# A change to a kernel

A Trainium2 kernel in raw Bass for eight cores. Each change is traced through the code before it is run; then its result is given, and at the end why.

## The inputs

From the reference program:

~~~python
kernel_name = 'mk_seq_postln_d1_jaxref_r4_e8eba2'
~~~

The reference program's inputs, by name, type and shape, before any split over the cores:

~~~text
L0_attn_x: float32 [1, 4096, 512]
L0_attn_Wq: float32 [512, 512]
L0_attn_Wk: float32 [512, 512]
L0_attn_Wv: float32 [512, 512]
L0_attn_Wg: float32 [512, 512]
L0_attn_Wp: float32 [512, 512]
L0_ffn_W_up: float32 [2048, 512]
L0_ffn_W_gate: float32 [2048, 512]
L0_ffn_W_down: float32 [512, 2048]
~~~

## The kernel

This version passes the check below. Parts that the changes do not touch are left out, as marked.

~~~python
from contextlib import ExitStack
import numpy as np
import concourse.bass as bass
import concourse.mybir as mybir
from concourse.alu_op_type import AluOpType as ALU
ACT = mybir.ActivationFunctionType
AX = mybir.AxisListType
F32 = mybir.dt.float32
F32R = mybir.dt.float32r
F16 = mybir.dt.float16
F8 = mybir.dt.float8e4
P = 128
CORES = 8
TOKENS, D, E = 4096, 512, 2048
KT = D // P
ET = E // P
OWN = TOKENS // CORES
TT = OWN // P
PREFIX = (TOKENS - OWN) // P
BLOCK_OF_CORE = (7, 5, 2, 0, 6, 4, 3, 1)
FIRST = 4
PAIRS = (PREFIX - FIRST) // 2
HALF = D // 2
X_SLOTS = 2
KV_SLOTS = 4
T_SLOTS = 4
PIECE = 1024
MATS = 3
PER_MAT = D * E // (P * PIECE)
PIECES = MATS * PER_MAT
# ... lines 31 to 37 stand in the diff
LAST_PARTS = [slice(0, D - P), slice(D - P, D)]
ROW_SCALE = 64.0
H_SCALE = 8.0
RMS_EPS = float(np.finfo(np.float32).eps)
LN_EPS = 1e-5
NORM_FLOOR = 1e-30
QUANT_EPS = 1e-8
V_, K_ = range(2)
UP, GATE = range(2)
PARTS = ((0, 0), (0, 1), (1, 0))
EARLY = [("fv", t) for t in range(FIRST)] + [("fk", t) for t in range(FIRST)]
PLAIN = [(kind, c) for c in range(FIRST, FIRST + 2) for kind in ("pk", "pv")]
OWNED = [(kind, m) for kind in ("k", "v", "q", "g", "s") for m in range(4)]
FULL = EARLY + PLAIN + OWNED
# ... lines 52 to 59 left out
ORDER_FULL = {use: n + 1 for n, use in enumerate(FULL)}
# ... lines 61 to 67 left out
PRODUCTS = ("P1", "P2", "P6", "P7", "P5", "P3", "P4")
A11, A12, A22, S1, S2, S3, S4 = range(7)
T1, T2, T3, T4 = range(4)
# ... lines 71 to 82 left out
    return use[0] in ("k", "q", "g")
# ... lines 84 to 102 left out
def coded(t):
    return CODE_ORDER.index(t) + 1
# ... lines 105 to 116 left out
def build(nc, x_first, x_rows, x_pairs, x_own_t, x_own_rows, w_vk, w_late, w_ffn, out):
    ctx = ExitStack()
    def sem(name):
        return ctx.enter_context(nc.semaphore(name))
    def sb(name, shape, dt, where=ctx):
        return where.enter_context(nc.sbuf_tensor(name, shape, dt))
    def overlay(*lives):
        made = []
        for n, life in enumerate(lives):
            stack = ctx if n == len(lives) - 1 else ExitStack()
            made.append([sb(*buffer, stack) for buffer in life])
            if stack is not ctx:
                stack.close()
        return made
    causal = sb("causal", [P, P], F32)
    ident = sb("ident", [P, P], F32)
    ones = sb("ones", [P, P], F32)
    warm = sb("warm", [P, 1], F32)
    minus_half = sb("minus_half", [P, FIRST], F32)
    minus_one = sb("minus_one", [P, 2], F32)
    norm = sb("norm", [P, PREFIX], F32R)
    rest = sb("rest", [P, PREFIX], F32)
    ident_r = sb("ident_r", [P, P], F32R)
    ssq = sb("ssq", [P, PREFIX], F32)
    rms = sb("rms", [P, PREFIX], F32)
    ssq_own = sb("ssq_own", [P, TT], F32)
    rms_own = sb("rms_own", [P, TT], F32)
    asum = sb("asum", [P, PIECES], F32)
    msum = sb("msum", [P, MATS], F32)
    msum_all = sb("msum_all", [P, MATS], F32)
    scale = sb("scale", [P, MATS], F32)
    thr = sb("thr", [P, MATS], F32)
    nthr = sb("nthr", [P, MATS], F32)
    ffn_scale = sb("ffn_scale", [P, 6], F32)
    stats = sb("stats", [P, TT, 6], F32)
    ln = sb("ln", [P, TT, 2], F32)
    rstd = sb("rstd", [P, TT], F32)
    shift = sb("shift", [P, TT], F32)
    stats2 = sb("stats2", [P, TT + 1, 6], F32)
    ln2 = sb("ln2", [P, TT, 2], F32)
    rstd2 = sb("rstd2", [P, TT], F32)
    (raw_vk, raw_first), (_, stage_e), (codes,) = overlay(
# ... lines 159 to 165 stand in the diff
        [("w_t_high", [P, 4, 2, D], F32), ("t_raw", [P, 4, 2, D], F32)],
        [("w_t", [P, 2, 4, 2, D], F32R)],
        [("w_q", [P, 2, KT, D], F32R), ("w_g", [P, 2, KT, D], F32R)],
        [("kv", [P, 2, KT, D], F32R)],
        [("hT", [P, 2, ET, OWN], F16)])
    (rows,), (late,) = overlay(
        [("rows", [P, X_SLOTS, 2, D], F32)],
        [("late", [P, LATE_SLOTS, 2, D], F32)])
# ... lines 174 to 184 stand in the diff
        [("x_early", [P, 2, KT, FIRST * P], F32R)],
        [("x_odd_rest", [P, 10, HALF], F32), ("odd_raw", [P, 4, HALF], F32)],
        [("x_odd", [P, 2, 7, HALF], F32R), ("stage_s", [P, PIECE], F32)],
        [("gate_place", [P, KT, OWN], F32), ("stage_c", [P, 2, PIECE], F32)],
        [("gateT", [P, KT, OWN], F32), ("sT", [P, 2, (4 + 3 + 2 + 1) * P], F32R)])
    (u32, y32, yT, silu_u, h32), (kT, v_own), (kv_parts,) = overlay(
        [("u32", [P, TT, D], F32), ("y32", [P, TT, D], F32), ("yT", [P, 2, KT, OWN], F16), ("silu_u", [P, 2, OWN], F32),
# ... lines 192 to 198 stand in the diff
    below = sb("below", [P, PIECE], F16)
# ... lines 200 to 205 stand in the diff
        return x_odd if q % 2 else x_even
    def combined_raw(q):
        return odd_raw if q % 2 else even_raw
    def slot_of_piece(s):
        if s < RESIDENT:
            return stage_r[:, s, :]
        if s < STREAM:
            return stage_e[:, (s - RESIDENT + 2) % SPARE, :]
        if s == STREAM:
            return stage_s[:]
        return stage_d[:] if s == STREAM + 3 else stage_c[:, s - STREAM - 1, :]
    def bank(use):
        kind, n = use
        if kind == "fk":
            return state[n]
        if kind == "fv":
            return work[n]
        if use in PLAIN:
            return work[PLAIN.index(use)]
        return work[(ORDER_OWN[use] + 3) % 4]
    bank_x, bank_z = work[0], work[2]
    def bank_y(q):
        return work[1] if q % 2 else work[3]
    def norm_bank(q):
        return bank_y(q)
    def slot32(use):
        return t32[:, (ORDER_SPLIT[use] - 1) % T_SLOTS, :]
    def columns(use):
        return OWN - P * use[1] if use[0] == "s" else D
    def parts_of(use, part):
# ... lines 236 to 242 left out
        if kind == "s":
            return score_parts(n, part)
        return kv_parts[:, n % KV_SLOTS, kind in ("fv", "pv"), part, :]
    def score_parts(j, part):
        first = sum(OWN - P * i for i in range(j))
        return sT[:, part, first:first + OWN - P * j]
    warm_ready, ones_ready, consts_ready, fill_done = (sem(n) for n in ("warm_ready", "ones_ready", "consts_ready", "fill_done"))
    first_loaded = [sem(f"first_loaded{k}") for k in range(KT)]
    vk_loaded = [[sem(f"vk_loaded{k}_{n}") for n in range(2)] for k in range(KT)]
    x_loaded = [sem(f"x_loaded{s}") for s in range(X_SLOTS)]
    rows_loaded = [sem(f"rows_loaded{s}") for s in range(X_SLOTS)]
    piece_loaded = [sem(f"piece_loaded{s}") for s in range(STREAM + 4)]
    traw_ready, thi_ready, tlo_ready = sem("traw_ready"), sem("thi_ready"), sem("tlo_ready")
    norm_ready, rest_ready, norms_spread, inverse_ready, ident_ready = (sem(n) for n in ("norm_ready", "rest_ready", "norms_spread", "inverse_ready", "ident_ready"))
    x_scaled, combined = sem("x_scaled"), sem("combined")
    product_done, snapshot_taken, quarter_added, quarter_silu = (
        sem(n) for n in ("product_done", "snapshot_taken", "quarter_added", "quarter_silu"))
    late_loaded = [sem(f"late_loaded{s}") for s in range(LATE_SLOTS)]
    rows_own_loaded = sem("rows_own_loaded")
    firsthi_ready, firstlo_ready = sem("firsthi_ready"), sem("firstlo_ready")
    whi_ready, wlo_ready, latehi_ready, latelo_ready = (sem(n) for n in ("whi_ready", "wlo_ready", "latehi_ready", "latelo_ready"))
    ssq_own_ready, ms_own_ready, rms_own_ready, row_spread, rms_row_ready = (
        sem(n) for n in ("ssq_own_ready", "ms_own_ready", "rms_own_ready", "row_spread", "rms_row_ready"))
    bank_full, bank_read, bank_scaled, function_done = (sem(n) for n in ("bank_full", "bank_read", "bank_scaled", "function_done"))
    masked, hi_ready, lo_ready = sem("masked"), sem("hi_ready"), sem("lo_ready")
    ssq_ready, rms_eps_ready, rms_ready = sem("ssq_ready"), sem("rms_eps_ready"), sem("rms_ready")
    xhi_ready, xlo_ready = sem("xhi_ready"), sem("xlo_ready")
    chunk_done, state_done = sem("chunk_done"), sem("state_done")
    abs_done, msum_ready, msum_all_ready, thr_ready = (sem(n) for n in ("abs_done", "msum_ready", "msum_all_ready", "thr_ready"))
    small, scales_ready = sem("small"), sem("scales_ready")
    below_ready, piece_coded = sem("below_ready"), sem("piece_coded")
    kvhi_ready, kvlo_ready = sem("kvhi_ready"), sem("kvlo_ready")
    o_done, gated, oghi_ready, oglo_ready = (sem(n) for n in ("o_done", "gated", "oghi_ready", "oglo_ready"))
# ... lines 276 to 281 stand in the diff
        sem(n) for n in ("z_ready", "stats2_ready", "mean2_ready", "centred", "var2_ready", "rstd2_ready"))
    out_ready, last_half_ready, out_stored = sem("out_ready"), sem("last_half_ready"), sem("out_stored")
    def wait_bank_read(engine, use):
        if use[0] == "n":
            engine.wait_ge(rms_row_ready, 1)
        elif scaled(use):
            engine.wait_ge(bank_scaled, ORDER_COLUMNS[use])
        else:
            engine.wait_ge(bank_read, ORDER_ROWS[use])
    def wait_rows(engine, n):
        engine.wait_ge(rows_loaded[n % X_SLOTS], 16 * (n // X_SLOTS + 1))
# ... lines 293 to 298 left out
    block = ctx.enter_context(nc.Block())
    @block.sync
    def _(sp):
# ... lines 302 to 309 left out
        def load_piece(n):
            t, slot = LOADS[n]
            if earlier_in_slot(n):
                before = earlier_in_slot(n)[-1]
                old = LOADS[before][0]
                if last_load(old) == before:
                    sp.wait_ge(piece_coded, coded(old))
# ... lines 317 to 342 left out
        sp.wait_ge(bank_full, len(EARLY))
# ... lines 344 to 362 left out
        sp.wait_ge(product_done, product(PAIRS - 1, "P4"))
# ... lines 364 to 374 left out
        for tt in range(TT - 1):
            sp.wait_ge(out_ready, tt + 1)
            sp.dma_start(out[tt], y32[:, tt, :]).then_inc(out_stored, 16)
        for done, half in zip(((out_ready, TT), (last_half_ready, 1)), LAST_PARTS):
# ... lines 379 to 382 left out
    def _(pe):
        def passes(dst, lhs, rhs, start, stop):
            for n, (a, b) in enumerate(PARTS):
                mm = pe.matmul(dst, lhs(a), rhs(b), start=start and n == 0, stop=stop and n == 2, skip_group_check=True)
# ... lines 387 to 399 left out
        def early(kind, n, k, parts):
            for t in range(FIRST):
                for a, b in parts:
                    mm = pe.matmul(bank((kind, t))[:], x_early[:, a, k, t * P:(t + 1) * P], w_kv[:, n, b, k, :],
# ... lines 404 to 406 left out
        def project(kind, n, c):
            pe.wait_ge(bank_read, ORDER_ROWS["fv", PLAIN.index((kind, c))])
            for k in range(KT):
                tile = k if c == FIRST else KT + (k + 2) % KT
                block, first = tile // 2, tile % 2 * P
                mm = passes(bank((kind, c))[:], lambda a: x_even[:, a, block, first:first + P],
                            lambda b: w_kv[:, n, b, k, :], k == 0, k == KT - 1)
            mm.then_inc(bank_full, 1)
        def multiply(q, dst, block, other, start=True):
            for k in range(2):
                mm = passes(dst[:], lambda a: x_parts(q)[:, a, block, k * P:(k + 1) * P], lambda b: other(b, k), start and k == 0, k == 1)
# ... lines 418 to 424 left out
        def spread_norms(q):
# ... lines 426 to 433 left out
            for n, c in enumerate(chunks_of(q)):
                mm = pe.matmul(norm_bank(q)[:, n * P:(n + 1) * P], norm[:, c:c + 1].broadcast_to((P, P)), ident_r[:], start=n == 0,
                               stop=True, skip_group_check=True)
            mm.then_inc(norms_spread, 1)
        def add_to_state(c, tiles=range(KT)):
# ... lines 439 to 441 left out
            for t in tiles:
                mm = passes(state[t][:], lambda a: kv_parts[:, c % KV_SLOTS, 0, a, t * P:(t + 1) * P],
# ... lines 444 to 481 left out
        def own_transposed(kind, weight, m, needed=None):
            free_bank((kind, m))
            for k in range(KT):
                if needed is not None and m == 0:
                    pe.wait_ge(latelo_ready, needed + k // 2 + 1)
                mm = passes(bank((kind, m))[:], lambda a: weight[:, a, k, m * P:(m + 1) * P], lambda b: x_own[:, b, k, :],
                            k == 0, k == KT - 1)
            mm.then_inc(bank_full, 1)
        def own_v(t):
            free_bank(("v", t))
            for k in range(KT):
                mm = passes(bank(("v", t))[:], lambda a: x_own[:, a, k, t * P:(t + 1) * P], lambda b: w_kv[:, V_, b, k, :],
                            k == 0, k == KT - 1)
            mm.then_inc(bank_full, 1)
        def scores(j):
            free_bank(("s", j))
            for m in range(KT):
                if j == 0:
                    pe.wait_ge(lo_ready, ORDER_SPLIT["q", m])
                mm = passes(bank(("s", j))[:, 0:OWN - P * j], lambda a: kT[:, a, m, j * P:(j + 1) * P],
# ... lines 502 to 506 left out
        def own_values(m):
            for j in range(TT):
                if m == 0:
                    pe.wait_ge(lo_ready, ORDER_SPLIT["s", j])
                mm = passes(state[m][:, j * P:OWN], lambda a: v_own[:, j, a, m * P:(m + 1) * P],
# ... lines 512 to 514 left out
        for _ in range(WARM_UP):
# ... lines 516 to 542 left out
        for t in range(TT):
            mm = pe.matmul(bank(("n", 0))[:, t * P:(t + 1) * P], rms_own[:, t:t + 1].broadcast_to((P, P)), ident[:], start=t == 0,
                           stop=True, skip_group_check=True)
        mm.then_inc(row_spread, 1)
# ... lines 547 to 565 left out
        def project_out(tt, k):
            mm = passes(work[tt][:], lambda a: ogT[:, a, k, tt * P:(tt + 1) * P], lambda b: w_out[:, b, k, :],
                        k == 0, k == KT - 1)
            if k == KT - 1:
                mm.then_inc(wp_done, 1)
        def transpose_y(tt):
            pe.wait_ge(y_ready, tt + 1)
            for k in range(KT):
                mm = pe.transpose(work[tt][:, k * P:(k + 1) * P], y32[:, tt, k * P:(k + 1) * P], ident[:])
            mm.then_inc(yT_done, 1)
        pe.wait_ge(latelo_ready, LATE)
        for k in range(KT - 1):
            pe.wait_ge(oglo_ready, k + 1)
# ... lines 579 to 581 left out
        pe.wait_ge(oglo_ready, KT)
        for tt in range(2):
# ... lines 584 to 592 left out
        def expand(t, which, first=0, last=TT - 1):
            dst, done = (state[t % 2], up_done) if which == UP else (state[2 + t % 2], gate_done)
            cols = slice(first * P, (last + 1) * P)
            for k in range(KT):
                for part in range(2):
                    mm = pe.matmul(dst[:, cols], codes[:, which * ET + t, k * P:(k + 1) * P], yT[:, part, k, cols],
                                   start=part == 0 and k == 0, stop=part == 1 and k == KT - 1, skip_group_check=True)
            if last == TT - 1:
                mm.then_inc(done, 1)
        def contract(t, dst, tt, cols=slice(0, D)):
            for part in range(2):
                mm = pe.matmul(dst, hT[:, part, t, tt * P:(tt + 1) * P], codes[:, 2 * ET + t, cols],
                               start=t == 0 and part == 0, stop=t == ET - 1 and part == 1, skip_group_check=True)
            if t == ET - 1:
                mm.then_inc(down_done, 1)
        def expand_some(tt, *some):
            pe.wait_ge(yTlo_ready, tt + 1)
            for t, which in some:
                expand(t, which, tt, tt)
        expand_some(0, (0, UP), (0, GATE), (1, UP), (1, GATE))
        transpose_y(2)
        expand_some(1, (0, UP), (0, GATE), (1, UP))
        transpose_y(3)
        expand_some(1, (1, GATE))
        expand_some(2, (0, UP), (0, GATE), (1, UP))
# ... lines 618 to 637 stand in the diff
    @block.scalar
    def _(act):
        def split_early(k):
            act.wait_ge(first_loaded[k], 16)
            act.activation(x_early[:, 0, k, :], raw_first[:, k, :], ACT.Copy).then_inc(firsthi_ready, 1)
            for n in (V_, K_):
                act.wait_ge(vk_loaded[k][n], 16)
                act.activation(w_kv[:, n, 0, k, :], raw_vk[:, k, n, :], ACT.Copy).then_inc(whi_ready, 1)
        def split_late(n):
            wait_late(act, n)
            ks = slice(2 * (n % 2), 2 * (n % 2) + 2)
            if n < WQ:
                act.wait_ge(piece_coded, max(coded(t) for t, slot in LOADS if slot < RESIDENT and last_load(t) == LOADS.index((t, slot))))
                dst = x_own[:, 0, ks, :]
            elif n < WP:
                act.wait_ge(product_done, product(PAIRS - 1, "P4"))
                dst = (w_q if n < WG else w_g)[:, 0, ks, :]
            else:
                act.wait_ge(bank_full, ORDER_FULL["v", TT - 1])
                dst = w_out[:, 0, ks, :]
            act.activation(dst, late[:, n % LATE_SLOTS], ACT.Copy).then_inc(latehi_ready, 1)
        def function_of(use):
            kind, n = use
            if kind == "g":
                wait_bank_read(act, use)
                act.activation(gateT[:, n, :], gateT[:, n, :], ACT.Tanh, scale=0.5).then_inc(function_done, 1)
                return
            e, cols = ORDER_SPLIT[use], columns(use)
            if scaled(use):
                wait_bank_read(act, use)
                act.activation(slot32(use), slot32(use), ACT.Silu).then_inc(function_done, 1)
                act.wait_ge(function_done, ORDER_COLUMNS[use])
            else:
                act.wait_ge(bank_full, ORDER_FULL[use])
                if e > T_SLOTS:
                    act.wait_ge(lo_ready, e - T_SLOTS)
                if kind == "s":
                    act.activation(slot32(use)[:, 0:cols], bank(use)[:, 0:cols], ACT.Copy).then_inc(bank_read, 1)
                    act.wait_ge(masked, n + 1)
                else:
                    act.wait_ge(*((rms_own_ready, 1) if kind == "v" else (rms_ready, 1 if n < FIRST else 2)))
                    norms = rms_own if kind == "v" else rms
                    act.activation(slot32(use), bank(use)[:], ACT.Silu, scale=norms[:, n:n + 1]).then_inc(bank_read, 1)
# ... lines 681 to 687 left out
            elif kind == "q":
                act.wait_ge(product_done, product(PAIRS - 1, "P4"))
            elif kind == "s":
                act.wait_ge(piece_coded, PIECES)
            act.activation(parts_of(use, 0), slot32(use)[:, 0:cols], ACT.Copy).then_inc(hi_ready, 1)
        def silu_of(q, which):
            use = quarters(q)[which]
            act.wait_ge(rest_ready, q)
            if which == V_A:
                act.wait_ge(product_done, product(q, "P3"))
                act.wait_ge(lo_ready, ORDER_SPLIT[use] - T_SLOTS)
                src = bank_y(q)[:]
            else:
                act.wait_ge(quarter_added, added(q, which))
                src = slot32(use)
            act.activation(slot32(use), src, ACT.Silu, scale=rest[:, use[1]:use[1] + 1]).then_inc(quarter_silu, 1)
        def high_of(q, which):
            use = quarters(q)[which]
            act.wait_ge(quarter_silu, quarter(q, which))
            act.wait_ge(chunk_done, use[1] - KV_SLOTS + 1)
            act.activation(parts_of(use, 0), slot32(use), ACT.Copy).then_inc(hi_ready, 1)
        def keep(q, name, dst):
# ... lines 710 to 716 left out
            act.activation(dst[:], bank_y(q)[:], ACT.Copy).then_inc(snapshot_taken, 1)
# ... lines 718 to 758 left out
        for use in SPLIT[:2]:
            function_of(use)
        square_x(0)
        for use in SPLIT[2:2 + FIRST]:
            function_of(use)
        square_x(1)
        for use in SPLIT[2 + FIRST:2 * FIRST]:
# ... lines 766 to 817 left out
        for n, use in enumerate(("v", t) for t in range(TT)):
# ... lines 819 to 823 left out
        for t in range(KT):
            act.wait_ge(state_done, t + 1)
            act.wait_ge(bank_full, ORDER_FULL["q", KT - 1])
            act.activation(kv[:, 0, t, :], state[t][:], ACT.Copy).then_inc(kvhi_ready, 1)
# ... lines 828 to 830 left out
            function_of(("s", j))
        for n in range(2):
            split_late(WP + n)
        for m in range(KT):
            act.wait_ge(gated, m + 1)
            act.activation(ogT[:, 0, m, :], t32[:, m, :], ACT.Copy).then_inc(oghi_ready, 1)
        def norm_y(tt):
            act.wait_ge(shift_ready, tt + 1)
            act.activation(y32[:, tt, :], u32[:, tt, :], ACT.Identity, scale=rstd[:, tt:tt + 1],
                           bias=shift[:, tt:tt + 1]).then_inc(y_ready, 1)
        def high_y(tt):
# ... lines 842 to 858 stand in the diff
        act.activation(last, last, ACT.Copy, scale=rstd2[:, TT - 1:TT]).then_inc(last_half_ready, 1)
    @block.vector
    def _(dve):
        def low_early(k):
            dve.wait_ge(firsthi_ready, k + 1)
            dve.tensor_tensor(x_early[:, 1, k, :], raw_first[:, k, :], x_early[:, 0, k, :].bitcast(F32),
                              ALU.subtract).then_inc(firstlo_ready, 1)
            for n in (V_, K_):
                dve.wait_ge(whi_ready, 2 * k + n + 1)
                dve.tensor_tensor(w_kv[:, n, 1, k, :], raw_vk[:, k, n, :], w_kv[:, n, 0, k, :].bitcast(F32),
                                  ALU.subtract).then_inc(wlo_ready, 1)
        def low_late(n):
            ks = slice(2 * (n % 2), 2 * (n % 2) + 2)
            dst = x_own if n < WQ else w_q if n < WG else w_g if n < WP else w_out
            dve.wait_ge(latehi_ready, n + 1)
            dve.tensor_tensor(dst[:, 1, ks, :], late[:, n % LATE_SLOTS], dst[:, 0, ks, :].bitcast(F32),
                              ALU.subtract).then_inc(latelo_ready, 1)
        def scale_bank(use):
            kind, n = use
            dve.wait_ge(bank_full, ORDER_FULL[use])
            if kind != "g":
                dve.wait_ge(lo_ready, ORDER_SPLIT[use] - T_SLOTS)
            dve.tensor_tensor(gateT[:, n, :] if kind == "g" else slot32(use), bank(use)[:], rms_row[:],
                              ALU.mult).then_inc(bank_scaled, 1)
        def low_part(use):
            kind, n = use
            e, cols = ORDER_SPLIT[use], columns(use)
            if kind == "s":
                wait_bank_read(dve, use)
                diagonal = slot32(use)[:, 0:P]
                dve.tensor_tensor(diagonal, diagonal, causal[:], ALU.mult).then_inc(masked, 1)
            dve.wait_ge(hi_ready, e)
            dve.tensor_tensor(parts_of(use, 1), slot32(use)[:, 0:cols], parts_of(use, 0).bitcast(F32),
                              ALU.subtract).then_inc(lo_ready, 1)
        def low_plain():
            dve.wait_ge(xhi_ready, 1)
            hi = x_even[:, 0, 0:4, :].bitcast(F32)
            dve.tensor_tensor(x_even[:, 1, 0:4, :], x_raw[:, 0].rearrange("p c (b k) t -> p (c b) (k t)", b=2), hi,
                              ALU.subtract).then_inc(xlo_ready, 1)
        def scale_x(q):
# ... lines 899 to 902 left out
            dve.tensor_tensor(raw, raw, norms, ALU.mult).then_inc(x_scaled, 1)
        def combine_x(q):
            raw = x_raw[:, q % X_SLOTS].rearrange("p c k t -> p (c k t)")
            a11, a12, a22, a21 = (raw[:, n * HALF:(n + 1) * HALF] for n in range(4))
            s1, s2, s3, s4 = (combined_raw(q)[:, n - S1, :] for n in (S1, S2, S3, S4))
            if q == 1:
                dve.wait_ge(bank_full, len(EARLY))
            elif q == 2:
                dve.wait_ge(bank_full, len(EARLY) + len(PLAIN))
            else:
                dve.wait_ge(product_done, product(q - 2, "P4"))
            dve.wait_ge(x_scaled, q)
            dve.tensor_tensor(s1, a22, a21, ALU.add).then_inc(combined, 1)
            dve.tensor_tensor(s3, a11, a21, ALU.subtract).then_inc(combined, 1)
            dve.wait_ge(combined, 4 * q - 3)
            dve.tensor_tensor(s2, s1, a11, ALU.subtract).then_inc(combined, 1)
            dve.wait_ge(combined, 4 * q - 1)
            dve.tensor_tensor(s4, a12, s2, ALU.subtract).then_inc(combined, 1)
        def low_x(q):
            dve.wait_ge(xhi_ready, x_split(q) - 1)
            raw = x_raw[:, q % X_SLOTS].rearrange("p c (b k) t -> p (c b) (k t)", b=2)
            dve.tensor_tensor(x_parts(q)[:, 1, 0:3, :], raw[:, 0:3, :], x_parts(q)[:, 0, 0:3, :].bitcast(F32),
                              ALU.subtract).then_inc(xlo_ready, 1)
        def low_combined(q):
            dve.wait_ge(xhi_ready, x_split(q))
            dve.tensor_tensor(x_parts(q)[:, 1, 3:7, :], combined_raw(q)[:], x_parts(q)[:, 0, 3:7, :].bitcast(F32),
                              ALU.subtract).then_inc(xlo_ready, 1)
        def low_t(n):
            dve.wait_ge(traw_ready, 4)
            dve.wait_ge(thi_ready, n + 1)
            dve.tensor_tensor(w_t[:, 1, n], t_raw[:, n], w_t[:, 0, n].bitcast(F32), ALU.subtract).then_inc(tlo_ready, 1)
        def add_up(q, which):
            use = quarters(q)[which]
            kept, src, name = {K_A: (of_p1_p5, bank_x, "P2"), V_B: (of_p1_p5, bank_z, "P7"), K_B: (of_p6, bank_z, "P4")}[which]
            dve.wait_ge(snapshot_taken, snapshot(q, {K_A: "P1", V_B: "P5", K_B: "P6"}[which]))
            dve.wait_ge(product_done, product(q, name))
            dve.wait_ge(lo_ready, ORDER_SPLIT[use] - T_SLOTS)
            dve.tensor_tensor(slot32(use), src[:], kept[:], ALU.add).then_inc(quarter_added, 1)
        def sum_of_mat(m):
            dve.wait_ge(abs_done, max(summed(t) for t in range(PER_MAT * m, PER_MAT * (m + 1))))
            dve.tensor_reduce(msum[:, m:m + 1], asum[:, PER_MAT * m:PER_MAT * (m + 1)], AX.X, ALU.add).then_inc(msum_ready, 1)
# ... lines 944 to 977 left out
        for use in SPLIT[:2 * FIRST]:
# ... lines 979 to 1060 left out
        for t in range(KT):
            dve.wait_ge(kvhi_ready, t + 1)
            dve.tensor_tensor(kv[:, 1, t, :], state[t][:], kv[:, 0, t, :].bitcast(F32), ALU.subtract).then_inc(kvlo_ready, 1)
# ... lines 1064 to 1073 left out
        for m in range(KT):
            dve.wait_ge(o_done, m + 1)
            dve.wait_ge(function_done, len(BY_COLUMNS))
            dve.scalar_tensor_tensor(out=t32[:, m, :], in0=gateT[:, m, :], scalar=1.0, in1=state[m][:],
                                     op0=ALU.add, op1=ALU.mult).then_inc(gated, 1)
            dve.wait_ge(oghi_ready, m + 1)
            dve.tensor_tensor(ogT[:, 1, m, :], t32[:, m, :], ogT[:, 0, m, :].bitcast(F32), ALU.subtract).then_inc(oglo_ready, 1)
        def add_residual(tt):
            dve.wait_ge(wp_done, tt + 1)
            dve.scalar_tensor_tensor(out=u32[:, tt, :], in0=work[tt][:], scalar=0.5, in1=rows_own[:, tt, :],
                                     op0=ALU.mult, op1=ALU.add).then_inc(u_ready, 1)
# ... lines 1085 to 1088 left out
        def low_y(tt):
            dve.wait_ge(yThi_ready, tt + 1)
            hi = yT[:, 0, :, tt * P:(tt + 1) * P]
            dve.scalar_tensor_tensor(out=yT[:, 1, :, tt * P:(tt + 1) * P], in0=work[tt][:].rearrange("p (k t) -> p k t", k=KT),
                                     scalar=ROW_SCALE, in1=hi, op0=ALU.mult, op1=ALU.subtract).then_inc(yTlo_ready, 1)
        dve.wait_ge(rows_own_loaded, 16)
        for tt in range(3):
            add_residual(tt)
        low_y(0)
        add_residual(3)
# ... lines 1099 to 1106 stand in the diff
                dve.wait_ge(hlo_ready, t)
            dve.scalar_tensor_tensor(out=h32[:], in0=silu_u[:, t % 2, :], scalar=ffn_scale[:, 1:2], in1=state[2 + t % 2][:],
# ... lines 1109 to 1114 stand in the diff
            dve.scalar_tensor_tensor(out=z, in0=src, scalar=ffn_scale[:, 2:3], in1=z,
                                     op0=ALU.mult, op1=ALU.add).then_inc(z_ready, 1)
            dve.wait_ge(z_ready, n + 1)
            dve.bn_stats(stats2[:, n, :], z).then_inc(stats2_ready, 1)
        def norm_out(tt, parts, cols):
            dve.wait_ge(stats2_ready, tt + parts)
            dve.bn_aggr(ln2[:, tt, :], stats2[:, tt:tt + parts, :].rearrange("p n s -> p (n s)")).then_inc(mean2_ready, 1)
            dve.wait_ge(mean2_ready, tt + 1)
            dve.tensor_scalar(ln2[:, tt, 1:2], ln2[:, tt, 1:2], LN_EPS, None, ALU.add).then_inc(var2_ready, 1)
            if cols.stop < D:
                left = y32[:, tt, cols.stop:D]
                dve.tensor_scalar(left, left, ln2[:, tt, 0:1], None, ALU.subtract).then_inc(centred, 1)
            dve.wait_ge(rstd2_ready, tt + 1)
            dve.tensor_scalar(y32[:, tt, cols], y32[:, tt, cols], ln2[:, tt, 0:1], rstd2[:, tt:tt + 1], ALU.subtract,
                              ALU.mult).then_inc(out_ready, 1)
        for tt in range(TT - 1):
            add_ffn(tt, work[tt][:], tt, slice(0, D))
            norm_out(tt, 1, slice(0, D))
        for n, half in enumerate(LAST_PARTS):
            add_ffn(TT - 1 + n, LAST_BANKS[n][:, 0:half.stop - half.start], TT - 1, half)
        norm_out(TT - 1, len(LAST_PARTS), LAST_PARTS[0])
    @block.gpsimd
    def _(pool):
# ... lines 1138 to 1145 left out
        def rms_of(first, last, done):
            cols = slice(first, last)
            pool.wait_ge(ssq_ready, last)
            pool.tensor_scalar(ssq[:, cols], ssq[:, cols], 1.0 / D, RMS_EPS, ALU.mult, ALU.add).then_inc(rms_eps_ready, 1)
            pool.wait_ge(rms_eps_ready, done)
            pool.tensor_tensor(rms[:, cols], ssq[:, cols], minus_half[:, 0:last - first], ALU.pow).then_inc(rms_ready, 1)
        def norms_of(q):
            first, last = FIRST + 2 * q, FIRST + 2 * q + 2
# ... lines 1154 to 1160 left out
            pool.tensor_tensor(rest[:, cols], rest[:, cols], rms[:, cols], ALU.mult).then_inc(rest_ready, 1)
        def combine_weights():
            top, bottom = ([raw_vk[:, 2 * n:2 * n + 2, which, :] for which in (K_, V_)] for n in range(2))
            pool.wait_ge(wlo_ready, 2 * KT)
            t1, t2, t3, t4 = (t_raw[:, n] for n in range(4))
            pool.tensor_tensor(t1, top[1], top[0], ALU.subtract).then_inc(traw_ready, 1)
            pool.tensor_tensor(t3, bottom[1], top[1], ALU.subtract).then_inc(traw_ready, 1)
            rms_of(FIRST, FIRST + 2, 2)
            pool.wait_ge(traw_ready, 1)
            pool.tensor_tensor(t2, bottom[1], t1, ALU.subtract).then_inc(traw_ready, 1)
            norms_of(1)
            pool.wait_ge(traw_ready, 3)
            pool.tensor_tensor(t4, bottom[0], t2, ALU.subtract).then_inc(traw_ready, 1)
# ... lines 1174 to 1178 left out
        combine_weights()
        for q in range(2, PAIRS):
            norms_of(q)
            for m in SUMMED_IN:
                if SUMMED_IN[m] + 2 == q:
                    pool.wait_ge(msum_ready, m + 1)
                    pool.partition_all_reduce(msum_all[:, m:m + 1], msum[:, m:m + 1], P, bass.bass_isa.ReduceOp.add).then_inc(msum_all_ready, 1)
        pool.wait_ge(ssq_own_ready, TT)
        pool.tensor_scalar(ssq_own[:], ssq_own[:], 1.0 / D, RMS_EPS, ALU.mult, ALU.add).then_inc(ms_own_ready, 1)
        pool.wait_ge(ms_own_ready, 1)
# ... lines 1189 to 1194 stand in the diff
            pool.wait_ge(var_ready, tt + 1)
# ... lines 1196 to 1201 stand in the diff
    ctx.close()
def kernel(**inputs):
    import concourse.bacc as bacc
    from concourse.bass_utils import run_bass_kernel_spmd
    f = {n: np.asarray(a) for n, a in inputs.items()}
    def contraction_first(w):
        o, i = w.shape
        return w.T.reshape(i // P, P, o).transpose(1, 0, 2)
    w_vk = np.ascontiguousarray(np.stack([contraction_first(f[f"L0_attn_W{n}"]).transpose(1, 0, 2) for n in "vk"], 1))
    w_late = np.ascontiguousarray(np.concatenate(
        [contraction_first(f[f"L0_attn_W{n}"]).reshape(P, KT // 2, 2, D).transpose(1, 0, 2, 3) for n in "qgp"]))
    mats = [contraction_first(f[f"L0_ffn_W_{n}"]).reshape(P, KT, ET, P).transpose(0, 2, 1, 3).reshape(P, PER_MAT, PIECE)
# ... lines 1214 to 1218 left out
    def x_of(block):
        own = x[block * OWN:(block + 1) * OWN]
        earlier = np.zeros((PREFIX * P, D), x.dtype)
        count = block * OWN
        earlier[slice(0, count) if block >= CORES // 2 else slice(PREFIX * P - count, PREFIX * P)] = x[:count]
        first, pairs = earlier[:FIRST * P], earlier[FIRST * P:].reshape(PAIRS, 2, P, KT, P).transpose(0, 4, 1, 3, 2)
        pairs = np.stack([pairs[:, :, 0], pairs[:, :, 1, [2, 3, 0, 1]]], 2)
        return {"x_first": np.ascontiguousarray(first.T.reshape(KT, P, FIRST * P)),
                "x_rows": np.ascontiguousarray(rows_in_pairs(earlier)),
                "x_pairs": np.ascontiguousarray(pairs),
                "x_own_t": np.ascontiguousarray(own.T.reshape(KT // 2, 2, P, OWN).transpose(0, 2, 1, 3)),
                "x_own_rows": np.ascontiguousarray(own.reshape(TT, P, D).transpose(1, 0, 2))}
    in_maps = [{**x_of(block), "w_vk": w_vk, "w_late": w_late, "w_ffn": w_ffn} for block in BLOCK_OF_CORE]
# ... lines 1232 to 1238 left out
~~~

## The check

Each version is built for the chip and then run in the instruction-level simulator with its race detector on. The run must end, and the outputs must be finite and agree with the reference within bounds. A version can fail by a data race, a semaphore race, a deadlock, NaN or inf, wrong values, a read of memory that it has not written, or a refusal by the build. The simulator fills memory that was never written with NaN and refuses most reads of bytes that still belong to an earlier tile.

## Change 1, to the kernel above

~~~diff
--- before.py
+++ after.py
@@ -31,7 +31,10 @@
 RESIDENT = 4
 SPARE = 4
 WARM_UP = 9
-TAIL = 8
+TAIL = 11
+WHOLE = 4
+FFN_PAIRS = (ET - WHOLE) // 2
+CONTRACT_IN = {0: 0, 1: 1, 2: 2, 4: 3, FFN_PAIRS: 4}
 LATE_SLOTS = 2
 XO, WQ, WG, WP = 0, 2, 4, 6
 LATE = 8
@@ -159,7 +162,9 @@
         [("raw_vk", [P, KT, 2, D], F32), ("raw_first", [P, KT, FIRST * P], F32)],
         [("codes_first", [P, PER_MAT, PIECE], F8), ("stage_e", [P, SPARE, PIECE], F32)],
         [("codes", [P, MATS * ET, D], F8)])
-    (w_kv,), (ogT, w_out) = overlay(
+    (u_pair, g_pair, h_pair, of_f1, of_f6, of_f5), (w_kv,), (ogT, w_out) = overlay(
+        [("u_pair", [P, 2, 2, OWN], F32), ("g_pair", [P, 2, 2, OWN], F32), ("h_pair", [P, 2, OWN], F32), ("of_f1", [P, D], F32),
+         ("of_f6", [P, 2, D], F32), ("of_f5", [P, D], F32)],
         [("w_kv", [P, 2, 2, KT, D], F32R)],
         [("ogT", [P, 2, KT, OWN], F32R), ("w_out", [P, 2, KT, D], F32R)])
     (_, t_raw), (w_t,), (w_q, w_g), (kv,), (hT,) = overlay(
@@ -174,11 +179,13 @@
     (x_raw,), (rows_own,) = overlay(
         [("x_raw", [P, X_SLOTS, 2, KT, P], F32)],
         [("rows_own", [P, TT, D], F32)])
-    (_, even_raw), (x_even,), (qT,) = overlay(
+    (_, even_raw), (x_even,), (qT,), (y_columns, y_t) = overlay(
         [("x_even_rest", [P, 10, HALF], F32), ("even_raw", [P, 4, HALF], F32)],
         [("x_even", [P, 2, 7, HALF], F32R)],
-        [("qT", [P, 2, KT, OWN], F32R)])
-    (stage_r,), (x_own,) = overlay(
+        [("qT", [P, 2, KT, OWN], F32R)],
+        [("y_columns", [P, KT, OWN], F32), ("y_t", [P, 2, 4, 2, HALF], F16)])
+    (s_codes,), (stage_r,), (x_own,) = overlay(
+        [("s_codes", [P, 4, ET - WHOLE, HALF], F8)],
         [("stage_r", [P, RESIDENT, PIECE], F32)],
         [("x_own", [P, 2, KT, OWN], F32R)])
     (x_early,), (_, odd_raw), (x_odd, stage_s), (_, stage_c), (gateT, sT) = overlay(
@@ -192,7 +199,7 @@
          ("h32", [P, OWN], F32)],
         [("kT", [P, 2, KT, OWN], F32R), ("v_own", [P, TT, 2, D], F32R)],
         [("kv_parts", [P, KV_SLOTS, 2, 2, D], F32R)])
-    t32 = sb("t32", [P, T_SLOTS, D], F32)
+    (y_t_raw,), (t32,) = overlay([("y_t_raw", [P, 4, 2, HALF], F32)], [("t32", [P, T_SLOTS, D], F32)])
     (of_p1_p5, of_p6), (stage_d,) = overlay(
         [("of_p1_p5", [P, D], F32), ("of_p6", [P, D], F32)],
         [("stage_d", [P, PIECE], F32)])
@@ -200,6 +207,9 @@
     (magnitudes,), (rms_row,) = overlay([("magnitudes", [P, PIECE], F16)], [("rms_row", [P, OWN], F32)])
     state = [ctx.enter_context(nc.psum_tensor(f"state{t}", [P, D], F32)) for t in range(4)]
     work = [ctx.enter_context(nc.psum_tensor(f"work{t}", [P, D], F32)) for t in range(4)]
+    def ffn_banks(s):
+        return state[2 * (s % 2)], state[2 * (s % 2) + 1]
+    ffn_bank_x = work[TT - 1]
     first_late_code = last_load(LATE_CODES[1])
     LAST_BANKS = (work[TT - 1], state[0])
     def x_parts(q):
@@ -276,6 +286,12 @@
     wp_done, u_ready, stats_ready, mean_ready, var_ready, rstd_ready, shift_ready, y_ready = (
         sem(n) for n in ("wp_done", "u_ready", "stats_ready", "mean_ready", "var_ready", "rstd_ready", "shift_ready", "y_ready"))
     yT_done, yThi_ready, yTlo_ready = sem("yT_done"), sem("yThi_ready"), sem("yTlo_ready")
+    y_copied, y_combined, y_thi_ready, y_tlo_ready, s_codes_ready = (
+        sem(n) for n in ("y_copied", "y_combined", "y_thi_ready", "y_tlo_ready", "s_codes_ready"))
+    ffn_done = {name: sem(f"ffn_done_{name}") for name in PRODUCTS}
+    ffn_kept = {name: sem(f"ffn_kept_{name}") for name in ("P1", "P6", "P5")}
+    up0_added, gate1_added, gate0_added, up0_silu, up1_silu = (
+        sem(n) for n in ("up0_added", "gate1_added", "gate0_added", "up0_silu", "up1_silu"))
     up_done, gate_done, down_done = sem("up_done"), sem("gate_done"), sem("down_done")
     silu_ready, h_ready, hhi_ready, hlo_ready = (sem(n) for n in ("silu_ready", "h_ready", "hhi_ready", "hlo_ready"))
     z_ready, stats2_ready, mean2_ready, centred, var2_ready, rstd2_ready = (
@@ -618,20 +634,89 @@
         expand_some(3, (0, UP), (0, GATE))
         expand_some(2, (1, GATE))
         expand_some(3, (1, UP), (1, GATE))
-        for t in range(ET):
-            if t + 2 < ET:
-                pe.wait_ge(h_ready, t + 1)
-                for which in (UP, GATE):
-                    expand(t + 2, which)
-            if t < ET - TAIL:
+        for t in range(WHOLE - 2):
+            pe.wait_ge(h_ready, t + 1)
+            for which in (UP, GATE):
+                expand(t + 2, which)
+        def ffn_multiply(s, name, dst, block, other, start=True):
+            for n in range(2):
+                for k in range(2):
+                    for part in range(2):
+                        first = n == 0 and k == 0 and part == 0
+                        mm = pe.matmul(dst[:, n * HALF:(n + 1) * HALF], block(WHOLE + 2 * s + n, k), other(part, k),
+                                       start=start and first, stop=k == 1 and part == 1, skip_group_check=True)
+            mm.then_inc(ffn_done[name], 1)
+        def code_block(which, half):
+            return lambda t, k: codes[:, which * ET + t, (2 * half + k) * P:(2 * half + k + 1) * P]
+        def code_sum(n):
+            return lambda t, k: s_codes[:, n - S1, t - WHOLE, k * P:(k + 1) * P]
+        def y_block(half, tokens):
+            return lambda part, k: yT[:, part, 2 * half + k, tokens * HALF:(tokens + 1) * HALF]
+        def y_sum(n):
+            return lambda part, k: y_t[:, part, n, k, :]
+        def ffn_first(s):
+            y, _ = ffn_banks(s)
+            if s < 2:
+                pe.wait_ge(*((silu_ready, WHOLE - 1) if s == 0 else (h_ready, WHOLE - 1)))
+            else:
+                pe.wait_ge(up1_silu, s - 1)
+            ffn_multiply(s, "P1", y, code_block(UP, 0), y_block(0, 0))
+        def ffn_second(s):
+            y, z = ffn_banks(s)
+            if s == 0:
+                pe.wait_ge(y_copied, TT)
+            else:
+                pe.wait_ge(up0_added, s)
+            ffn_multiply(s, "P2", ffn_bank_x, code_block(UP, 1), y_block(1, 0))
+            pe.wait_ge(s_codes_ready, 4 * (s + 1))
+            pe.wait_ge(y_tlo_ready, 1)
+            pe.wait_ge(ffn_kept["P1"], s + 1)
+            ffn_multiply(s, "P6", y, code_sum(S2), y_sum(T2), start=False)
+        def ffn_third(s):
+            _, z = ffn_banks(s)
+            pe.wait_ge(y_tlo_ready, 2)
+            if s < 2:
+                pe.wait_ge(*((silu_ready, WHOLE) if s == 0 else (h_ready, WHOLE)))
+            else:
+                pe.wait_ge(gate0_added, s - 1)
+            ffn_multiply(s, "P7", z, code_sum(S3), y_sum(T3))
+        def ffn_fourth(s):
+            y, _ = ffn_banks(s)
+            pe.wait_ge(ffn_kept["P6"], s + 1)
+            ffn_multiply(s, "P5", y, code_sum(S1), y_sum(T1), start=False)
+        def ffn_fifth(s):
+            y, _ = ffn_banks(s)
+            pe.wait_ge(ffn_kept["P5"], s + 1)
+            ffn_multiply(s, "P3", y, code_sum(S4), y_block(1, 1), start=False)
+        def ffn_sixth(s):
+            _, z = ffn_banks(s)
+            pe.wait_ge(gate1_added, s + 1)
+            ffn_multiply(s, "P4", z, code_block(GATE, 1), y_sum(T4), start=False)
+        for s in range(FFN_PAIRS + 1):
+            if s < FFN_PAIRS:
+                ffn_first(s)
+            if s:
+                ffn_fourth(s - 1)
+            if s in CONTRACT_IN:
+                t = CONTRACT_IN[s]
                 pe.wait_ge(hlo_ready, t + 1)
                 for tt in range(TT - 1):
                     contract(t, work[tt][:], tt)
+            if s < FFN_PAIRS:
+                ffn_second(s)
+            if s:
+                ffn_fifth(s - 1)
+            if s < FFN_PAIRS:
+                ffn_third(s)
+            if s:
+                ffn_sixth(s - 1)
         for tt in range(TT - 1):
             for t in range(ET - TAIL, ET):
                 if tt == 0:
                     pe.wait_ge(hlo_ready, t + 1)
                 contract(t, work[tt][:], tt)
+        pe.wait_ge(up0_added, FFN_PAIRS)
+        pe.wait_ge(up1_silu, FFN_PAIRS)
         for dst, half in zip(LAST_BANKS, LAST_PARTS):
             for t in range(ET):
                 contract(t, dst[:, 0:half.stop - half.start], TT - 1, half)
@@ -842,17 +927,67 @@
             act.wait_ge(yT_done, tt + 1)
             act.activation(yT[:, 0, :, tt * P:(tt + 1) * P], work[tt][:].rearrange("p (k t) -> p k t", k=KT), ACT.Copy,
                            scale=ROW_SCALE).then_inc(yThi_ready, 1)
+        def copy_y(tt):
+            act.activation(y_columns[:, :, tt * P:(tt + 1) * P], work[tt][:].rearrange("p (k t) -> p k t", k=KT), ACT.Copy).then_inc(y_copied, 1)
+        def high_y_t(n):
+            act.wait_ge(y_combined, 3 + n)
+            act.activation(y_t[:, 0, 2 * n:2 * n + 2], y_t_raw[:, 2 * n:2 * n + 2], ACT.Copy, scale=ROW_SCALE).then_inc(y_thi_ready, 1)
         for tt in range(TT):
             norm_y(tt)
             high_y(tt)
+            copy_y(tt)
         act.wait_ge(scales_ready, 3)
-        for t in range(ET):
+        for t in range(WHOLE):
             act.wait_ge(up_done, t + 1)
             if t >= 2:
                 act.wait_ge(h_ready, t - 1)
             act.activation(silu_u[:, t % 2, :], state[t % 2][:], ACT.Silu, scale=ffn_scale[:, 0:1]).then_inc(silu_ready, 1)
             act.wait_ge(h_ready, t + 1)
             act.activation(hT[:, 0, t, :], h32[:], ACT.Copy).then_inc(hhi_ready, 1)
+            if t < 2:
+                high_y_t(t)
+        def ffn_keep(s, name):
+            act.wait_ge(ffn_done[name], s + 1)
+            if name == "P1":
+                dst = of_f1[:]
+                if s:
+                    act.wait_ge(up0_added, s)
+            elif name == "P6":
+                dst = of_f6[:, s % 2]
+                if s > 1:
+                    act.wait_ge(gate0_added, s - 1)
+            else:
+                dst = of_f5[:]
+                if s:
+                    act.wait_ge(gate1_added, s)
+            act.activation(dst, ffn_banks(s)[0][:], ACT.Copy).then_inc(ffn_kept[name], 1)
+        def silu_up0(s):
+            act.wait_ge(up0_added, s + 1)
+            u = u_pair[:, s % 2, :, 0:HALF]
+            act.activation(u, u, ACT.Silu, scale=ffn_scale[:, 0:1]).then_inc(up0_silu, 1)
+        def silu_up1(s):
+            act.wait_ge(ffn_done["P3"], s + 1)
+            if s > 1:
+                act.wait_ge(h_ready, WHOLE + 2 * (s - 1))
+            act.activation(u_pair[:, s % 2, :, HALF:D], ffn_banks(s)[0][:].rearrange("p (n t) -> p n t", n=2), ACT.Silu,
+                           scale=ffn_scale[:, 0:1]).then_inc(up1_silu, 1)
+        def high_pair(s):
+            act.wait_ge(h_ready, WHOLE + 2 * (s + 1))
+            act.activation(hT[:, 0, WHOLE + 2 * s:WHOLE + 2 * s + 2, :], h_pair[:], ACT.Copy).then_inc(hhi_ready, 2)
+        for s in range(FFN_PAIRS + 1):
+            if s < FFN_PAIRS:
+                ffn_keep(s, "P1")
+            if s:
+                ffn_keep(s - 1, "P5")
+            if s > 1:
+                high_pair(s - 2)
+            if s < FFN_PAIRS:
+                ffn_keep(s, "P6")
+            if s:
+                silu_up1(s - 1)
+            if s < FFN_PAIRS:
+                silu_up0(s)
+        high_pair(FFN_PAIRS - 1)
         last = y32[:, TT - 1, LAST_PARTS[1]]
         act.wait_ge(centred, 1)
         act.wait_ge(rstd2_ready, TT)
@@ -1099,8 +1234,24 @@
         low_y(1)
         low_y(2)
         low_y(3)
+        def combine_y():
+            dve.wait_ge(y_copied, TT)
+            dve.wait_ge(oglo_ready, KT)
+            (b11, b12), (b21, b22) = ([y_columns[:, 2 * half:2 * half + 2, t * HALF:(t + 1) * HALF] for t in range(2)] for half in range(2))
+            t1, t2, t3, t4 = (y_t_raw[:, n] for n in range(4))
+            dve.tensor_tensor(t1, b12, b11, ALU.subtract).then_inc(y_combined, 1)
+            dve.tensor_tensor(t3, b22, b12, ALU.subtract).then_inc(y_combined, 1)
+            dve.wait_ge(y_combined, 1)
+            dve.tensor_tensor(t2, b22, t1, ALU.subtract).then_inc(y_combined, 1)
+            dve.wait_ge(y_combined, 3)
+            dve.tensor_tensor(t4, b21, t2, ALU.subtract).then_inc(y_combined, 1)
+        def low_y_t(n):
+            dve.wait_ge(y_thi_ready, n + 1)
+            dve.scalar_tensor_tensor(out=y_t[:, 1, 2 * n:2 * n + 2], in0=y_t_raw[:, 2 * n:2 * n + 2], scalar=ROW_SCALE,
+                                     in1=y_t[:, 0, 2 * n:2 * n + 2], op0=ALU.mult, op1=ALU.subtract).then_inc(y_tlo_ready, 1)
+        combine_y()
         dve.wait_ge(scales_ready, 3)
-        for t in range(ET):
+        for t in range(WHOLE):
             dve.wait_ge(silu_ready, t + 1)
             dve.wait_ge(gate_done, t + 1)
             if t:
@@ -1109,6 +1260,45 @@
                                      op0=ALU.mult, op1=ALU.mult).then_inc(h_ready, 1)
             dve.wait_ge(hhi_ready, t + 1)
             dve.tensor_tensor(hT[:, 1, t, :], h32[:], hT[:, 0, t, :], ALU.subtract).then_inc(hlo_ready, 1)
+            if t < 2:
+                low_y_t(t)
+        def in_two(ap):
+            return ap.rearrange("p (n t) -> p n t", n=2)
+        def add_up0(s):
+            dve.wait_ge(ffn_kept["P1"], s + 1)
+            dve.wait_ge(ffn_done["P2"], s + 1)
+            dve.tensor_tensor(u_pair[:, s % 2, :, 0:HALF], in_two(ffn_bank_x[:]), in_two(of_f1[:]), ALU.add).then_inc(up0_added, 1)
+        def add_gate1(s):
+            dve.wait_ge(ffn_kept["P5"], s + 1)
+            dve.wait_ge(ffn_done["P7"], s + 1)
+            dve.tensor_tensor(g_pair[:, s % 2, :, HALF:D], in_two(ffn_banks(s)[1][:]), in_two(of_f5[:]), ALU.add).then_inc(gate1_added, 1)
+        def add_gate0(s):
+            dve.wait_ge(ffn_kept["P6"], s + 1)
+            dve.wait_ge(ffn_done["P4"], s + 1)
+            dve.tensor_tensor(g_pair[:, s % 2, :, 0:HALF], in_two(ffn_banks(s)[1][:]), in_two(of_f6[:, s % 2]), ALU.add).then_inc(gate0_added, 1)
+        def hidden(s):
+            dve.wait_ge(up0_silu, s + 1)
+            dve.wait_ge(up1_silu, s + 1)
+            dve.wait_ge(gate0_added, s + 1)
+            dve.wait_ge(gate1_added, s + 1)
+            if s:
+                dve.wait_ge(hlo_ready, WHOLE + 2 * s)
+            dve.scalar_tensor_tensor(out=h_pair[:], in0=u_pair[:, s % 2], scalar=ffn_scale[:, 1:2], in1=g_pair[:, s % 2],
+                                     op0=ALU.mult, op1=ALU.mult).then_inc(h_ready, 2)
+        def low_pair(s):
+            ts = slice(WHOLE + 2 * s, WHOLE + 2 * s + 2)
+            dve.wait_ge(hhi_ready, WHOLE + 2 * (s + 1))
+            dve.tensor_tensor(hT[:, 1, ts, :], h_pair[:], hT[:, 0, ts, :], ALU.subtract).then_inc(hlo_ready, 2)
+        for s in range(FFN_PAIRS + 2):
+            if s > 1:
+                add_gate0(s - 2)
+                hidden(s - 2)
+            if 0 < s <= FFN_PAIRS:
+                add_gate1(s - 1)
+            if s < FFN_PAIRS:
+                add_up0(s)
+            if s > 1:
+                low_pair(s - 2)
         def add_ffn(n, src, tt, cols):
             z = y32[:, tt, cols]
             dve.wait_ge(down_done, n + 1)
@@ -1189,6 +1379,21 @@
         pool.tensor_tensor(rms_own[:], ssq_own[:], minus_half[:], ALU.pow).then_inc(rms_own_ready, 1)
         pool.wait_ge(msum_ready, MATS)
         pool.partition_all_reduce(msum_all[:, MATS - 1:MATS], msum[:, MATS - 1:MATS], P, bass.bass_isa.ReduceOp.add).then_inc(msum_all_ready, 1)
+        def combine_codes(s):
+            ts = slice(WHOLE + 2 * s, WHOLE + 2 * s + 2)
+            (a11, a12), (a21, a22) = ([codes[:, which * ET + ts.start:which * ET + ts.stop, half * HALF:(half + 1) * HALF] for half in range(2)]
+                                      for which in (UP, GATE))
+            s1, s2, s3, s4 = (s_codes[:, n, 2 * s:2 * s + 2, :] for n in range(4))
+            pool.tensor_tensor(s1, a21, a22, ALU.add, saturate=False).then_inc(s_codes_ready, 1)
+            pool.tensor_tensor(s3, a11, a21, ALU.subtract, saturate=False).then_inc(s_codes_ready, 1)
+            pool.wait_ge(s_codes_ready, 4 * s + 1)
+            pool.tensor_tensor(s2, s1, a11, ALU.subtract, saturate=False).then_inc(s_codes_ready, 1)
+            pool.wait_ge(s_codes_ready, 4 * s + 3)
+            pool.tensor_tensor(s4, a12, s2, ALU.subtract, saturate=False).then_inc(s_codes_ready, 1)
+        pool.wait_ge(piece_coded, coded(9))
+        pool.wait_ge(bank_full, ORDER_FULL["g", KT - 1])
+        for s in range(FFN_PAIRS - 2):
+            combine_codes(s)
         for tt in range(TT):
             pool.wait_ge(mean_ready, tt + 1)
             pool.tensor_scalar(ln[:, tt, 1:2], ln[:, tt, 1:2], LN_EPS, None, ALU.add).then_inc(var_ready, 1)
@@ -1196,6 +1401,8 @@
             pool.tensor_tensor(rstd[:, tt:tt + 1], ln[:, tt, 1:2], minus_half[:, 0:1], ALU.pow).then_inc(rstd_ready, 1)
             pool.wait_ge(rstd_ready, tt + 1)
             pool.tensor_scalar(shift[:, tt:tt + 1], ln[:, tt, 0:1], rstd[:, tt:tt + 1], -1.0, ALU.mult, ALU.mult).then_inc(shift_ready, 1)
+        for s in range(FFN_PAIRS - 2, FFN_PAIRS):
+            combine_codes(s)
         for tt in range(TT):
             pool.wait_ge(var2_ready, tt + 1)
             pool.tensor_tensor(rstd2[:, tt:tt + 1], ln2[:, tt, 1:2], minus_half[:, 0:1], ALU.pow).then_inc(rstd2_ready, 1)
~~~

### Trace

1. Hunks in order.
- Constants: `TAIL` 11, `WHOLE` 4, `FFN_PAIRS` 6, `CONTRACT_IN`.
- Overlays: six pair buffers over `w_kv`/`ogT`/`w_out`; `y_columns`, `y_t` over `qT`; `s_codes` over `stage_r`/`x_own`; `y_t_raw` over `t32`.
- Banks: `ffn_banks(s)` is state 0/1 or 2/3; `ffn_bank_x` is `work[3]`.
- Twenty new semaphores.
- PE: four whole tiles, then six pairs as seven products, then the tail contractions.
- ACT: `copy_y`, `high_y_t`, keeps, silus, `high_pair`.
- DVE: `combine_y`, `low_y_t`, adds, `hidden`, `low_pair`.
- Pool: `combine_codes` before and after the row norms.

2. Space. The pair buffers take 8192+8192+4096+2048+4096+2048 = 28672 bytes under a last life of 32768. `y_columns` 8192 + `y_t` 8192 = 16384, equal to `qT`, and becomes the reserved life. `s_codes` is 4·12·256 = 12288 under 16384. `y_t_raw` is 8192, equal to `t32`. Nothing grows.

3. Are reused bytes free? `y_columns` is written after `act.wait_ge(yT_done, tt + 1)`, and PE matmuls complete in order, so the scores have finished reading `qT`. `y_t_raw` waits `oglo_ready` KT, the last reader of `t32`. `of_f1` is first written after `ffn_done["P1"]`, which follows every `project_out`. `s_codes` waits `bank_full` at `ORDER_FULL["g", KT - 1]`; k, v, q and g are the PE readers of `x_own`, and all precede it. These close.

4. Are the codes ready for Pool? Pairs 0..3 read rows 4..11 and 20..27, pieces 2..5 and 10..13, behind `coded(9)`. `CODE_ORDER` is left out, so nothing is concluded. Pairs 4 and 5 come after `mean_ready`, which is downstream of ACT's `piece_coded, PIECES` wait for the scores.

5. Algebra. S1=A21+A22, S3=A11-A21, S2=S1-A11, S4=A12-S2; T1=B12-B11, T3=B22-B12, T2=B22-T1, T4=B21-T2. Up, tokens 0: P1+P2, `add_up0`. Up, tokens 1: bank y after P1+P6+P5+P3. Gate 1: P7 + `of_f5` (P1+P6+P5). Gate 0: P7+P4 + `of_f6` (P1+P6). All four quadrants are right. If codes are ternary, the sums stay within ±4, exact in the 8-bit type. Both `yT` and `y_t` carry `ROW_SCALE`.

6. PSUM bits. `ffn_multiply` sets start only at n=0, k=0, part=0; this clears the whole bank's bits, so the n=1 half overwrites on its first write and adds afterwards. P6, P5, P3 and P4 use start=False and add. The Trainium skill's page on PSUM states this behaviour.

7. Bank handover. s=0: P1 to `state[0]` needs `silu_ready` 3; P7 to `state[1]` needs 4. s=1: `h_ready` 3 frees `state[2]`, 4 frees `state[3]`. s=2: `up1_silu` 1 and `gate0_added` 1. s=5: 4 and 4. P4 waits `gate1_added`, so P7 is read before it is extended. `work[3]`: P2(0) waits `y_copied` 4, and the earlier `yTlo_ready` 4 covers `low_y(3)`; later P2(s) waits `up0_added` s. The last block waits for 6 and 6. No PE write meets a reader here.

8. Can the loops stop? s=0: P1, keep P1, P2, P6, P7, `add_up0(0)`, `silu_up0(0)`. s=1: P5(0) after keep P6; keep P5(0); `add_gate1(0)`; P3(0); P4(0). s=2: `add_gate0(0)` and `hidden(0)` raise `h_ready` to 6, ACT `high_pair(0)` passes, keep P6(2) has `gate0_added` 1, and `low_pair(0)` gives `hlo_ready` 6. s=6: `high_pair(4)` needs `h_ready` 14, from `hidden(4)`, whose `up1_silu` 5 came at s=5. DVE's s=7 gives `h_ready` 16, and ACT's last `high_pair(5)` passes. No cycle.

9. Contractions. `CONTRACT_IN` covers t=0..4 and the tail 5..15, sixteen in all. At s=6, t=4 needs `hlo_ready` 5 and meets 6. `hT` slots agree.

10. Pair buffer reuse. `u_pair[0]` is rewritten at s=2 by `add_up0` after `hidden(0)`, which waited `up0_silu` 1; `silu_up1(2)` waits `h_ready` 6. `of_f6` slot 0 waits `gate0_added` 1; `of_f5` waits `gate1_added`; `h_pair` waits `hlo_ready`, which implies the ACT read. Closed.

11. New neighbours on ACT: `norm_y(tt)`, `high_y(tt)`, `copy_y(tt)`. `high_y(tt)` ends with `yThi_ready` tt+1. `copy_y(tt)` has no wait and immediately reads `work[tt]` again. DVE's `low_y(tt)` has the single wait `yThi_ready, tt + 1`, then reads `in0=work[tt][:]`. Before the change ACT had finished with the bank when DVE began. Is anything now ordering `copy_y(tt)` against `low_y(tt)`? `y_copied` is waited on only by `combine_y`, after `low_y(3)`, and by P2. ACT waits on no `yTlo_ready` in the printed loop. Nothing separates them: `low_y(tt)` is released by the completion of `high_y(tt)`, and `copy_y(tt)` has no wait.

12. The two accesses cover all partitions and the same 2 KiB bank from ACT and DVE. By the Trainium skill's page on PSUM, any two different engines on one bank × quadrant at once collide, ScalarE read against VectorE read included, and readers mostly get wrong data. For tt=0, DVE may come late from `add_residual(2)`; for tt=1..3 it is likely waiting, so overlap is the natural schedule.

13. Other ACT/DVE pairs: the keeps and `silu_up1` read bank y, while DVE reads `work[3]` or bank z. No second collision.

14. Smaller doubts: increments of 2 on compute semaphores, where the skill speaks of 1; `saturate=False` on Pool's 8-bit outputs, on which it does not say. Neither is shown to fail.

15. Weighing: algebra, space, handover and progress hold. The one unordered pair is `copy_y(tt)` against `low_y(tt)` in one PSUM bank. If the detector counts read against read as a bank conflict, it is met before the pair products. If it counts only pairs with a write, the version would pass. The forecast is a PSUM bank conflict, with real doubt.

Verdict before the run: it fails with a data race (chance of passing: 47 in 100).

### Result

The version failed with a data race.

~~~text
PsumBankConflict: PSUM bank conflict (core 0): DVE READ(work0) and the earlier Activation READ(work0) both use PSUM bank 4, partitions 0-31, and nothing orders them: the earlier instruction is Activation instruction #292 and engine DVE is only synchronized with Activation instructions through #291.
Prior Instruction I-3411 : ACT Activation out=[dt.float32@y_columns_set:[[2048, 128], [512, 4], [1, 128]]] in=[dt.float32@work0_set:[[512, 128], [1, 512]], 0, 1, 0] func=ActivationFunctionType.Copy  update:S[y_copied]++1
Current Instruction I-4309 : DVE TensorScalarPtr wait:S[yThi_ready]>=1 out=[dt.float16@yT_set+2048:[[4096, 128], [512, 4], [1, 128]]] in=[dt.float32@work0_set:[[512, 128], [1, 512]], 64, dt.float16@yT_set:[[4096, 128], [512, 4], [1, 128]]] op0=AluOpType.mult reverse0=False op1=AluOpType.subtract reverse1=False apply_transpose=False is_tensor_scalar_addr=False is_scalar_tensor_tensor=True is_tensor_tensor_scan=False negate_second_output=False  update:S[yTlo_ready]++1
Prior Instruction Traceback:
  File 
~~~

## Trying a fix

Steps 11 and 12 found it: #292 is `copy_y(0)` (I-3411), DVE's `low_y(0)` (I-4309) waits only for `yThi_ready` 1, and both read `work0`, bank 4. The repair makes each `low_y(tt)` also wait for `y_copied` tt + 1, which covers all four banks.

~~~diff
--- before.py
+++ after.py
@@ -1224,4 +1224,5 @@
         def low_y(tt):
             dve.wait_ge(yThi_ready, tt + 1)
+            dve.wait_ge(y_copied, tt + 1)
             hi = yT[:, 0, :, tt * P:(tt + 1) * P]
             dve.scalar_tensor_tensor(out=yT[:, 1, :, tt * P:(tt + 1) * P], in0=work[tt][:].rearrange("p (k t) -> p k t", k=KT),
~~~

The count tt + 1 of `y_copied` is reached only when `copy_y(tt)` has finished reading, so DVE enters the bank afterwards. No cycle arises: `copy_y(0)` needs nothing from `low_y(0)` or `add_residual(3)`, and the later copies need only work that DVE has already passed. The remaining risk is a hidden second fault, above all `coded(9)` against the left-out `CODE_ORDER`, or the new pair products. Chance of passing: 82 in 100.

The patched version failed with a data race.

~~~text
RaceCondition: Single-core race (core 0)
WRITE(u_pair) without proper synchronization with prior op READ(u_pair) which is DVE instruction #341, but this WRITE is only synchronized with DVE instructions through #340.
Prior Instruction I-4378 : DVE TensorScalarPtr out=[dt.float32@h_pair_set:[[1024, 128], [1, 1024]]] in=[dt.float32@u_pair_set:[[2048, 128], [1, 1024]], dt.float32@ffn_scale_set+1:[[6, 128], [1, 1]], dt.float32@g_pair_set:[[2048, 128], [1, 1024]]] op0=AluOpType.mult reverse0=False op1=AluOpType.mult reverse1=False apply_transpose=False is_tensor_scalar_addr=False is_scalar_tensor_tensor=True is_tensor_tensor_scan=False negate_second_output=False  update:S[h_ready]+=2
[cut]
~~~

### A second try, on top of the first

The bank conflict is gone, and a fault that it hid now shows. DVE #341 (I-4378) is a `hidden`, which reads `u_pair`; a later write of `u_pair` is synchronized with DVE only through #340. The writing instruction is cut, so `add_up0(2)` is inferred. At `s` = 2, DVE runs `add_gate0(0)`, `hidden(0)`, `add_gate1(1)`, `add_up0(2)`, and the last rewrites slot 0. `hidden(0)` waits for `gate0_added` 1, which fits #340, but nothing before `add_up0(2)` waits for its `h_ready`. DVE program order alone does not cover the reuse, contrary to step 10. The repair makes `add_up0(s)` wait for `hidden(s - 2)`, whose count is WHOLE + 2 * (s - 1), as `silu_up1` does. The `g_pair` writes follow `low_pair(s - 2)`, whose `hhi_ready` wait implies that count; `h_pair` waits for `hlo_ready`.

~~~diff
--- before.py
+++ after.py
@@ -1267,4 +1267,6 @@
             return ap.rearrange("p (n t) -> p n t", n=2)
         def add_up0(s):
+            if s > 1:
+                dve.wait_ge(h_ready, WHOLE + 2 * (s - 1))
             dve.wait_ge(ffn_kept["P1"], s + 1)
             dve.wait_ge(ffn_done["P2"], s + 1)
~~~

Four whole tiles leave `h_ready` at 4, and each `hidden` adds 2, so `add_up0(2)` waits for 6 and `add_up0(5)` for 12. Each count comes from a `hidden` earlier in DVE's own order, so no deadlock arises. Both halves of `u_pair` then wait for the old reads. What may remain is the left-out `CODE_ORDER`, or a later fault that this race hid, such as in the last contractions. Chance of passing: 83 in 100.

The patched version passed the check.

The pass shows that the two orders together satisfy the check; the patched version was not run on a chip. It agrees with the inference that an `add_up0` was the unordered write, since only the `add_up0` calls gained a wait. The cut message does not name it, and `add_up0(2)` is the first that reuses a slot. The patch cures both faults, because each wait names a count that the earlier read must raise. It gives up the overlap of `copy_y(tt)` with `low_y(tt)`. Placing `add_up0(s)` behind `low_pair(s - 2)` would be another place to order the reuse of `u_pair`; this was not run.

## Why change 1 failed

Two rules decide the case. The first comes from the Trainium skill's page on PSUM: two engines may not be in one bank × quadrant at once, reads against reads included. In the kernel before the change Activation had no second read of the bank, so the completion of `high_y(tt)` was the end of its use.

The second comes from the second run. The check asks that a compute write that reuses bytes stand behind a wait or an explicit drain that covers the last read, directly or through other waits, even where both instructions are on DVE. `h32` already had this protection through `dve.wait_ge(hlo_ready, t)`; `u_pair` is new and lacked it for the half that `add_up0` writes.

A chip would be harmed if the reads of the bank overlapped: that page measures a ScalarE read against a VectorE read as an error, with mostly wrong data. For `u_pair` no harm on a chip is shown: both instructions are in VectorE's in-order queue, with `add_gate1(1)` between `hidden(0)` and `add_up0(2)`, so that wait may only meet the demand of the check. This kernel was not run on a chip.

The trace in hindsight. The forecast was right. Step 11 decided it, and step 12 supplied the read-against-read rule. The result settles the doubt in step 15, "If the detector counts read against read": it does.

Step 10 claims more than it shows at "Closed". It names the wait for `up0_silu` that orders Activation's write before `hidden(0)`, but none that orders DVE's later rewrite after that read. The check objected to this once the bank conflict was gone.

Step 4 met the unprinted `CODE_ORDER` and concluded nothing from it, and step 5 assumed ternary codes. The patched version passed with both left as they were.

To carry over. When a change adds a second read of a PSUM bank behind the instruction whose increment releases another engine, check that the other engine's wait covers the new read or that the new read waits for that engine. A read by ScalarE and a read by VectorE in the same bank and quadrant count as a conflict when nothing orders them. When a buffer is reused on one engine, look for a wait that covers its last read as well; issue order alone did not satisfy the check.
